# Pacing of the fp8 weight-rounding steps against the first token blocks of a fused retention and FFN kernel

A Trainium2 kernel in Tile, reviewed for correctness before it was run.

## The reference

~~~python
import numpy as np
import jax
import jax.numpy as jnp
def _softmax(x, axis=-1):
    return jax.nn.softmax(x, axis=axis)
def _gelu(x):
    return jax.nn.gelu(x, approximate=True)
def _silu(x):
    return jax.nn.silu(x)
def _sigmoid(x):
    return jax.nn.sigmoid(x)
def _layernorm(x, axis=-1, eps=1e-05):
    m = jnp.mean(x, axis=axis, keepdims=True)
    v = jnp.var(x, axis=axis, keepdims=True)
    return (x - m) / jnp.sqrt(v + eps)
def _scatter_add(tgt, idx, src, axis=0):
    return tgt.at[idx].add(src)
def _segment_sum(src, seg, n):
    return jax.ops.segment_sum(src, seg, n)
kernel_name = 'mk_sandwich_d1_jaxref_r4_2d3a0d'
def setup_inputs(seed: int=0):
    np.random.seed(seed)
    _w = jnp.asarray
    def _L0_attn_setup():
        import jax, jax.numpy as jnp
        import numpy as np
        D_MODEL = 512
        NHEAD = 16
        HEAD_DIM = D_MODEL // NHEAD
        B, L = (4, 1024)
        LN_EPS = 1e-05
        def _decay_lambda(beta):
            tiny = jnp.finfo(jnp.float32).tiny
            return jnp.clip(1.0 - jnp.power(2.0, -beta), tiny, 1.0 - 1e-09)
        def _retention_scan(v, lam):
            v_t = jnp.moveaxis(v, 1, 0)
            lam_b = lam[None, :, None]
            def step(state, vt):
                state = lam_b * state + vt
                return (state, state)
            init = jnp.zeros_like(v_t[0])
            _, out = jax.lax.scan(step, init, v_t)
            return jnp.moveaxis(out, 0, 1)
        def _layernorm(y, gamma, beta):
            mu = jnp.mean(y, axis=-1, keepdims=True)
            var = jnp.mean(jnp.square(y - mu), axis=-1, keepdims=True)
            return (y - mu) * jax.lax.rsqrt(var + LN_EPS) * gamma + beta
        key = jax.random.key(seed)
        ks = jax.random.split(key, 8)
        s = 1.0 / np.sqrt(D_MODEL)
        x = jax.random.normal(ks[0], (B, L, D_MODEL), dtype=jnp.float32)
        Wq = jax.random.uniform(ks[1], (D_MODEL, D_MODEL), jnp.float32, -s, s)
        Wv = jax.random.uniform(ks[2], (D_MODEL, D_MODEL), jnp.float32, -s, s)
        Wo = jax.random.uniform(ks[3], (D_MODEL, D_MODEL), jnp.float32, -s, s)
        Wg = jax.random.uniform(ks[4], (D_MODEL, D_MODEL), jnp.float32, -s, s)
        ln_gamma = jnp.ones((D_MODEL,), jnp.float32)
        ln_beta = jnp.zeros((D_MODEL,), jnp.float32)
        beta = 5.0 + 1.0 * (jnp.arange(NHEAD, dtype=jnp.float32) / float(NHEAD))
        return {'x': x, 'Wq': Wq, 'Wv': Wv, 'Wo': Wo, 'Wg': Wg, 'ln_gamma': ln_gamma, 'ln_beta': ln_beta, 'beta': beta}
    _L0_attn_in = _L0_attn_setup()
    def _L0_ffn_setup():
        import jax, jax.numpy as jnp
        import numpy as np
        B, S, H, I = (1, 64, 512, 1536)
        def _quantized_matmul(x, w, scale):
            wq = w.astype(jnp.float8_e4m3fn).astype(x.dtype)
            y = jnp.einsum('bsi,io->bso', x, wq)
            return y * scale
        key = jax.random.key(seed)
        ks = jax.random.split(key, 7)
        return {'x': jax.random.normal(ks[0], (B, S, H), dtype=jnp.float32), 'gate_w': jax.random.normal(ks[1], (H, I), dtype=jnp.float32) * 0.02, 'up_w': jax.random.normal(ks[2], (H, I), dtype=jnp.float32) * 0.02, 'down_w': jax.random.normal(ks[3], (I, H), dtype=jnp.float32) * 0.02, 'gate_scale': jax.random.uniform(ks[4], (I,), dtype=jnp.float32, minval=0.5, maxval=1.5), 'up_scale': jax.random.uniform(ks[5], (I,), dtype=jnp.float32, minval=0.5, maxval=1.5), 'down_scale': jax.random.uniform(ks[6], (H,), dtype=jnp.float32, minval=0.5, maxval=1.5)}
    _L0_ffn_in = _L0_ffn_setup()
    _d = {'L0_attn_x': _L0_attn_in['x'], 'L0_attn_Wq': _L0_attn_in['Wq'], 'L0_attn_Wv': _L0_attn_in['Wv'], 'L0_attn_Wo': _L0_attn_in['Wo'], 'L0_attn_Wg': _L0_attn_in['Wg'], 'L0_attn_ln_gamma': _L0_attn_in['ln_gamma'], 'L0_attn_ln_beta': _L0_attn_in['ln_beta'], 'L0_attn_beta': _L0_attn_in['beta'], 'L0_ffn_gate_w': _L0_ffn_in['gate_w'], 'L0_ffn_up_w': _L0_ffn_in['up_w'], 'L0_ffn_down_w': _L0_ffn_in['down_w'], 'L0_ffn_gate_scale': _L0_ffn_in['gate_scale'], 'L0_ffn_up_scale': _L0_ffn_in['up_scale'], 'L0_ffn_down_scale': _L0_ffn_in['down_scale']}
    _x0 = _d['L0_attn_x']
    _d['L0_attn_x'] = jax.random.normal(jax.random.fold_in(jax.random.key(seed), 1), (4, 1024, 512), dtype=_x0.dtype)
    del _x0
    return _d
def reference(L0_attn_x, L0_attn_Wq, L0_attn_Wv, L0_attn_Wo, L0_attn_Wg, L0_attn_ln_gamma, L0_attn_ln_beta, L0_attn_beta, L0_ffn_gate_w, L0_ffn_up_w, L0_ffn_down_w, L0_ffn_gate_scale, L0_ffn_up_scale, L0_ffn_down_scale):
    def _L0_attn_ref(x, Wq, Wv, Wo, Wg, ln_gamma, ln_beta, beta):
        import jax, jax.numpy as jnp
        import numpy as np
        D_MODEL = 512
        NHEAD = 16
        HEAD_DIM = D_MODEL // NHEAD
        B, L = (4, 1024)
        LN_EPS = 1e-05
        def _decay_lambda(beta):
            tiny = jnp.finfo(jnp.float32).tiny
            return jnp.clip(1.0 - jnp.power(2.0, -beta), tiny, 1.0 - 1e-09)
        def _retention_scan(v, lam):
            v_t = jnp.moveaxis(v, 1, 0)
            lam_b = lam[None, :, None]
            def step(state, vt):
                state = lam_b * state + vt
                return (state, state)
            init = jnp.zeros_like(v_t[0])
            _, out = jax.lax.scan(step, init, v_t)
            return jnp.moveaxis(out, 0, 1)
        def _layernorm(y, gamma, beta):
            mu = jnp.mean(y, axis=-1, keepdims=True)
            var = jnp.mean(jnp.square(y - mu), axis=-1, keepdims=True)
            return (y - mu) * jax.lax.rsqrt(var + LN_EPS) * gamma + beta
        Bsz, Ls, D = x.shape
        lam = _decay_lambda(beta)
        q = (x @ Wq.T).reshape(Bsz, Ls, NHEAD, HEAD_DIM)
        v = (x @ Wv.T).reshape(Bsz, Ls, NHEAD, HEAD_DIM)
        ret = _retention_scan(v, lam)
        out = (q * ret).reshape(Bsz, Ls, D)
        out = _layernorm(out, ln_gamma, ln_beta)
        g = jax.nn.silu(x @ Wg.T)
        out = out * g
        return out @ Wo.T
    def _L0_ffn_ref(x, gate_w, up_w, down_w, gate_scale, up_scale, down_scale):
        import jax, jax.numpy as jnp
        import numpy as np
        B, S, H, I = (1, 64, 512, 1536)
        def _quantized_matmul(x, w, scale):
            wq = w.astype(jnp.float8_e4m3fn).astype(x.dtype)
            y = jnp.einsum('bsi,io->bso', x, wq)
            return y * scale
        gate = jax.nn.silu(_quantized_matmul(x, gate_w, gate_scale))
        up = _quantized_matmul(x, up_w, up_scale)
        fuse = gate * up
        return _quantized_matmul(fuse, down_w, down_scale)
    x = L0_attn_x
    x = x + _layernorm(_L0_attn_ref(_layernorm(x, axis=-1), L0_attn_Wq, L0_attn_Wv, L0_attn_Wo, L0_attn_Wg, L0_attn_ln_gamma, L0_attn_ln_beta, L0_attn_beta), axis=-1)
    x = x + _layernorm(_L0_ffn_ref(_layernorm(x, axis=-1), L0_ffn_gate_w, L0_ffn_up_w, L0_ffn_down_w, L0_ffn_gate_scale, L0_ffn_up_scale, L0_ffn_down_scale), axis=-1)
    return x
~~~

## The kernel before

This version deadlocked:

~~~text
DeadlockException: Deadlock detected!
Tile x1nT_0_523 (needed by I-529, InstTensorCopy from kernel.py::62) is waiting for a slot of tag 'x1n' of pool 'big' (bufs=2); all of that tag's slots are held by scr_0_138, scr_1_139.
If the tiles on a line above must be live at the same time, raise bufs= for their tag or give some of them another tag.
  line 759, in kernel: with tile.TileContext(nc) as tc:
~~~

~~~python
import math
from contextlib import ExitStack
import concourse.bass as bass
import concourse.tile as tile
from concourse import mybir
from concourse.bass import ds, ts
from concourse.masks import make_identity
from concourse._compat import with_exitstack
F32 = mybir.dt.float32
I32 = mybir.dt.int32
F32R = mybir.dt.float32r
F8 = mybir.dt.float8e4
AF = mybir.ActivationFunctionType
ALU = mybir.AluOpType
P = 128
EPS = 1e-5
TINY = 2.0**-126
@with_exitstack
def retention_ffn_sandwich(
    ctx: ExitStack,
    tc: tile.TileContext,
    x: bass.AP,
    wqT: bass.AP,
    wvT: bass.AP,
    woT: bass.AP,
    wgT: bass.AP,
    gamma: bass.AP,
    lnb: bass.AP,
    beta: bass.AP,
    gate_w: bass.AP,
    up_w: bass.AP,
    down_w: bass.AP,
    gate_s: bass.AP,
    up_s: bass.AP,
    down_s: bass.AP,
    out: bass.AP,
    seq: int,
):
    nc = tc.nc
    NT, D = x.shape
    I = gate_w.shape[1]
    NC = D // P
    NI = I // P
    TB = 512
    NS = TB // P
    NB = NT // TB
    const = ctx.enter_context(tc.tile_pool(name="const", bufs=1))
    wpool = ctx.enter_context(tc.tile_pool(name="weights", bufs=1))
    xpool = ctx.enter_context(tc.tile_pool(name="x", bufs=2 * NS))
    big = ctx.enter_context(tc.tile_pool(name="big", bufs=1))
    work = ctx.enter_context(tc.tile_pool(name="work", bufs=2))
    small = ctx.enter_context(tc.tile_pool(name="small", bufs=3))
    dram = ctx.enter_context(tc.tile_pool(name="dram", bufs=2 * NS, space=bass.MemoryType.DRAM))
    ps_a = ctx.enter_context(tc.tile_pool(name="ps_a", bufs=2, space=bass.MemoryType.PSUM))
    ps_f = ctx.enter_context(tc.tile_pool(name="ps_f", bufs=2, space=bass.MemoryType.PSUM))
    ps_d = ctx.enter_context(tc.tile_pool(name="ps_d", bufs=1, space=bass.MemoryType.PSUM))
    class InOrder:
        def __init__(self, engine):
            self.engine = engine
        def __getattr__(self, name):
            op = getattr(self.engine, name)
            return lambda *args, **kwargs: tc.keep_in_program_order(op(*args, **kwargs))
    pe, dve, act, pool, sp = (
        InOrder(e) for e in (nc.tensor, nc.vector, nc.scalar, nc.gpsimd, nc.sync)
    )
    def load_x(t, s, queues):
        xt = xpool.tile([P, D], F32, tag="x", name=f"x_{t}_{s}")
        w = D // len(queues)
        for h, queue in enumerate(queues):
            queue.dma_start(xt[:, ts(h, w)], x[ds(t * TB + s * P, P), ts(h, w)])
        return xt
    x_first = [load_x(0, s, [sp, act]) for s in range(NS)]
    def load_const(src, cols, name):
        t = const.tile([P, cols], F32, tag=name, name=name)
        act.dma_start(t, src)
        return t
    def load_square(src, name):
        w = wpool.tile([P, NC, D], F32, tag=name, name=name)
        v = src.rearrange("(c p) f -> p c f", p=P)
        for h in range(2):
            sp.dma_start(w[:, 2 * h : 2 * h + 2, :], v[:, 2 * h : 2 * h + 2, :])
        return w
    beta_sb = load_const(beta, NC, "beta_sb")
    wv_sb = load_square(wvT, "wv_sb")
    wq_sb = load_square(wqT, "wq_sb")
    gamma_sb = load_const(gamma, NC, "gamma_sb")
    lnb_sb = load_const(lnb, NC, "lnb_sb")
    gs_sb = load_const(gate_s, NI, "gs_sb")
    us_sb = load_const(up_s, NI, "us_sb")
    ds_sb = load_const(down_s.to_broadcast([P, D]), D, "ds_sb")
    gate_sb = wpool.tile([P, NC, I], F32R, tag="gate_sb", name="gate_sb")
    up_sb = wpool.tile([P, NC, I], F32R, tag="up_sb", name="up_sb")
    down_sb = wpool.tile([P, NI, D], F32R, tag="down_sb", name="down_sb")
    gate_v = gate_w.rearrange("(c p) f -> p c f", p=P)
    up_v = up_w.rearrange("(c p) f -> p c f", p=P)
    down_v = down_w.rearrange("(c p) f -> p c f", p=P)
    PW = 2 * NC * P
    pieces = []
    for h in range(NI // 2):
        pieces += [
            (gate_sb[:, :, ts(h, 2 * P)], gate_v[:, :, ts(h, 2 * P)]),
            (up_sb[:, :, ts(h, 2 * P)], up_v[:, :, ts(h, 2 * P)]),
            (down_sb[:, ts(h, 2), :], down_v[:, ts(h, 2), :]),
        ]
    ident = const.tile([P, P], F32, tag="ident", name="ident")
    make_identity(nc, ident)
    mean_w = const.tile([P, P], F32, tag="mean_w", name="mean_w")
    dve.memset(mean_w, 1.0 / D)
    eps_sb = const.tile([P, 1], F32, tag="eps_sb", name="eps_sb")
    dve.memset(eps_sb, EPS)
    neg_low = const.tile([P, 1], F32, tag="neg_low", name="neg_low")
    dve.memset(neg_low, -(2.0**-6))
    low_unit = const.tile([P, 1], F32, tag="low_unit", name="low_unit")
    dve.memset(low_unit, 1.5 * 2.0**14)
    neg_max = const.tile([P, 1], F32, tag="neg_max", name="neg_max")
    dve.memset(neg_max, -448.0)
    nhalf = const.tile([P, NS], F32, tag="nhalf", name="nhalf")
    dve.memset(nhalf, -0.5)
    carry = const.tile([P, NC], F32, tag="carry", name="carry")
    NF = 2 * NI
    over = const.tile([P, NF], F32, tag="over", name="over")
    total = const.tile([P, 1], F32, tag="total", name="total")
    lam = const.tile([P, NC], F32, tag="lam", name="lam")
    def decay():
        act.activation(lam, beta_sb, AF.Exp, scale=-math.log(2.0))
        dve.tensor_scalar(lam, lam, -1.0, 1.0, ALU.mult, ALU.add)
        dve.tensor_scalar(lam, lam, TINY, 1.0, ALU.max, ALU.min)
    def scratch(n):
        t = big.tile([P, 4, PW], F32, tag="x1n", name=f"scr_{n}", bufs=2)
        return [(t[:, 2 * j, :], t[:, 2 * j + 1, :]) for j in range(2)]
    s0, s1 = scratch(0), scratch(1)
    NFIRST = 8
    places = [(s0, s1)[n % 2][n // 2 % 2] for n in range(NFIRST)]
    places += [s1[n % 2] for n in range(len(pieces) - NFIRST)]
    freed_by = [
        max((m for m in range(n) if places[m] is places[n]), default=None)
        for n in range(len(pieces))
    ]
    def as_dst(z, n):
        return z.rearrange("p (a b) -> p a b", a=pieces[n][0].shape[1])
    def load_piece(n):
        sp.dma_start(as_dst(places[n][0], n), pieces[n][1])
    def round_weights():
        def unit(n):
            w, c = places[n]
            dve.tensor_scalar(c.bitcast(I32), w.bitcast(I32), 0x7F800000, None, ALU.bitwise_and)
            open_units.append(c)
        def finish(n):
            w, c = places[n]
            units()
            dve.tensor_tensor(w, w, c, ALU.add)
            yield
            dve.tensor_tensor(pieces[n][0], as_dst(w, n), as_dst(c, n), ALU.subtract)
            for m in range(n + 1, len(pieces)):
                if freed_by[m] == n:
                    load_piece(m)
            yield
        unit(0)
        yield
        for n in range(len(pieces)):
            early = n + 1 < NFIRST
            if not early:
                yield from finish(n)
            if n + 1 < len(pieces):
                unit(n + 1)
                yield
            if early:
                yield from finish(n)
    open_units = []
    rounding = round_weights()
    def units():
        while open_units:
            c = open_units.pop(0)
            act.activation(c, c, AF.Relu, bias=neg_low)
            act.activation(c, c, AF.Identity, scale=1.5 * 2.0**20, bias=low_unit)
    def rounds(n, now=True):
        for _ in range(n):
            next(rounding, None)
            if now:
                units()
    def find_over():
        k = 0
        for j in range(4):
            for w in (gate_sb, up_sb, down_sb):
                v = w[:, ts(j, NI // 4), :] if w is down_sb else w[:, :, ts(j, I // 4)]
                for sign in (1.0, -1.0):
                    tag = "ret" if k >= 6 else "xn"
                    seen = work.tile(list(v.shape), F8, tag=tag, name=f"seen_{k}")
                    act.activation(
                        seen, v.bitcast(F32), AF.Relu, bias=neg_max, scale=sign,
                        accum_out=over[:, k : k + 1], saturate=False,
                    )
                    k += 1
                    yield
    search = find_over()
    def pass_over():
        dve.reduce_sum(total, over, mybir.AxisListType.X)
        po = ps_tile("over_all")
        pe.matmul(po[:, :1], mean_w, total, start=True, stop=True)
        dve.tensor_scalar(total, po[:, :1], 3e38, 3e38, ALU.mult, ALU.mult)
        dve.tensor_scalar(total, total, 0.0, None, ALU.mult)
        dve.tensor_scalar(ds_sb, ds_sb, total, None, ALU.add)
    def stats(src, mv):
        st = small.tile([P, 6], F32, tag="st", name="st")
        dve.bn_stats(st, src)
        dve.bn_aggr(mv, st)
    def rstd_in_place(var, n):
        pool.tensor_scalar(var, var, EPS, 1.0, ALU.add, ALU.mult)
        pool.tensor_tensor(var, var, nhalf[:, :n], ALU.pow)
    def moments(src):
        mv = small.tile([P, 2], F32, tag="mv", name="mv")
        stats(src, mv)
        rstd_in_place(mv[:, 1:2], 1)
        return mv
    def center_scale(dst, src, mv):
        dve.tensor_scalar(dst, src, mv[:, 0:1], mv[:, 1:2], ALU.subtract, ALU.mult)
    def project(po, w, col, parts, tokens=slice(None)):
        for c in range(NC):
            for h, part in enumerate(parts):
                pe.matmul(
                    po[:, tokens], w[:, c, ts(col, P)], part[:, c, tokens],
                    start=(c == 0 and h == 0), stop=(c == NC - 1 and h == len(parts) - 1),
                )
    homes = {"pa": ps_a, "pf": ps_f, "pd0": ps_d, "pd1": ps_d, "pd2": ps_d, "pd3": ps_d}
    def ps_tile(name, home="pa"):
        return homes[home].tile([P, TB], F32, tag=home, name=name)
    def turn(src, name):
        pt = ps_a.tile([P, NC, P], F32, tag="pa", name=name)
        for c in range(NC):
            pe.transpose(pt[:, c, :], src[:, ts(c, P)], ident)
        return pt
    class Retention:
        def __init__(self, t, xt=None):
            self.t = t
            self.xt = xt or [load_x(t, s, [sp]) for s in range(NS)]
            self.mv = small.tile([P, NS, 2], F32, tag="mv4", name=f"mv4_{t}", bufs=2)
            self.pv, self.pq, self.pg, self.ret, self.g = {}, {}, {}, {}, {}
            self.po, self.mvo, self.x1n, self.kept = {}, {}, {}, {}
        def stats(self, s):
            stats(self.xt[s], self.mv[:, s, :])
        def rstd(self, s=None):
            if s is None:
                rstd_in_place(self.mv[:, :, 1], NS)
            else:
                rstd_in_place(self.mv[:, s, 1:2], 1)
        def new_xnT(self):
            self.xnT = big.tile([P, NC, TB], F32, tag="xnT", name=f"xnT_{self.t}")
        def shift(self):
            mean, rstd = self.mv[:, :, 0], self.mv[:, :, 1]
            pool.tensor_scalar(mean, mean, -1.0, 1.0, ALU.mult, ALU.mult)
            pool.tensor_tensor(mean, mean, rstd, ALU.mult)
        def norm_x(self, s, shifted=False):
            tag, bufs = ("tok", 4) if self.t < 2 else ("xn", 2)
            xn = work.tile([P, D], F32, tag=tag, name=f"xn_{self.t}_{s}", bufs=bufs)
            if shifted:
                mean, rstd = self.mv[:, s, 0:1], self.mv[:, s, 1:2]
                act.activation(xn, self.xt[s], AF.Identity, bias=mean, scale=rstd)
            else:
                center_scale(xn, self.xt[s], self.mv[:, s, :])
            self.x1n[s] = xn
        def turn_x(self, s):
            act.copy(self.xnT[:, :, ts(s, P)], turn(self.x1n.pop(s), f"ptx_{self.t}_{s}"))
        def v(self, c, home="pa", tokens=slice(None)):
            if c not in self.pv:
                self.pv[c] = ps_tile(f"pv_{self.t}_{c}", home)
            project(self.pv[c], wv_sb, c, [self.xnT], tokens)
        def scan(self, c):
            home = big if self.t == 1 and c > 1 else work
            tag, bufs = ("fuse", 3) if home is big else ("ret", 2)
            self.ret[c] = ret = home.tile([P, TB], F32, tag=tag, name=f"ret_{self.t}_{c}", bufs=bufs)
            first = (self.t * TB) % seq == 0
            dve.tensor_tensor_scan(
                ret,
                lam[:, c : c + 1].to_broadcast([P, TB]),
                self.pv.pop(c),
                0.0 if first else carry[:, c : c + 1],
                ALU.mult,
                ALU.add,
            )
            dve.tensor_copy(carry[:, c : c + 1], ret[:, TB - 1 : TB])
        def q(self, c, home="pa"):
            self.pq[c] = ps_tile(f"pq_{self.t}_{c}", home)
            project(self.pq[c], wq_sb, c, [self.xnT])
        def y_of(self, c):
            if c == 0:
                self.y = big.tile([P, NC, TB], F32, tag="y", name=f"y_{self.t}")
                self.sum = work.tile([P, TB], F32, tag="rstd", name=f"ysum_{self.t}", bufs=1)
            y = self.y
            dve.tensor_tensor(y[:, c, :], self.pq.pop(c), self.ret.pop(c), ALU.mult)
            if c == 1:
                pool.tensor_tensor(self.sum, y[:, 0, :], y[:, 1, :], ALU.add)
            elif c > 1:
                pool.tensor_tensor(self.sum, self.sum, y[:, c, :], ALU.add)
        def mean(self):
            self.mu = ps_tile(f"mu_{self.t}")
            pe.matmul(self.mu, mean_w, self.sum, start=True, stop=True)
        def center(self):
            y = self.y
            self.sum = work.tile([P, TB], F32, tag="rstd", name=f"sqsum_{self.t}", bufs=1)
            for c in range(NC):
                dve.tensor_tensor(y[:, c, :], y[:, c, :], self.mu, ALU.subtract)
                if c == 0:
                    act.activation(self.sum, y[:, 0, :], AF.Square)
                else:
                    sq = work.tile([P, TB], F32, tag="ret", name=f"sq_{self.t}_{c}")
                    act.activation(sq, y[:, c, :], AF.Square)
                    pool.tensor_tensor(self.sum, self.sum, sq, ALU.add)
        def var(self):
            var = ps_tile(f"var_{self.t}")
            pe.matmul(var, mean_w, self.sum, start=True, stop=True)
            self.sum = work.tile([P, TB], F32, tag="rstd", name=f"rstd_{self.t}", bufs=1)
            act.activation(self.sum, var, AF.Sqrt, bias=eps_sb)
        def rstd_y(self):
            dve.reciprocal(self.sum, self.sum)
        def gate(self, c, home="pa"):
            self.pg[c] = ps_tile(f"pg_{self.t}_{c}", home)
            project(self.pg[c], wg_sb, c, [self.xnT])
        def silu(self, c):
            home = big if self.t == 0 and c == 3 else work
            tag = "fuse" if home is big else "sg"
            self.g[c] = home.tile([P, TB], F32, tag=tag, name=f"g_{self.t}_{c}", bufs=3)
            act.activation(self.g[c], self.pg.pop(c), AF.Silu)
        def g_of(self, c, home="pa"):
            self.gate(c, home)
            self.silu(c)
        def z(self, c):
            y = self.y
            dve.scalar_tensor_tensor(
                y[:, c, :], y[:, c, :], gamma_sb[:, c : c + 1], self.sum, ALU.mult, ALU.mult
            )
            dve.scalar_tensor_tensor(
                y[:, c, :], y[:, c, :], lnb_sb[:, c : c + 1], self.g.pop(c), ALU.add, ALU.mult
            )
        def o(self, s, home="pa"):
            self.po[s] = ps_tile(f"po_{self.t}_{s}", home)
            for c in range(NC):
                pe.matmul(
                    self.po[s], self.y[:, c, ts(s, P)], wo_sb[:, c, :],
                    start=(c == 0), stop=(c == NC - 1),
                )
        def o_moments(self, s):
            self.mvo[s] = moments(self.po[s])
        def x1_of(self, s):
            self.x1n[s] = work.tile([P, D], F32, tag="tok", name=f"x1n_{self.t}_{s}", bufs=4)
            center_scale(self.x1n[s], self.po.pop(s), self.mvo[s])
            pool.tensor_tensor(self.xt[s], self.xt[s], self.x1n[s], ALU.add)
            self.kept[s] = dram.tile([P, D], F32, tag="kept", name=f"kept_{self.t}_{s}")
            sp.dma_start(self.kept[s], self.xt[s])
        def x1_moments(self, s):
            self.mvo[s] = moments(self.xt[s])
        def x1n_of(self, s):
            center_scale(self.x1n[s], self.xt[s], self.mvo.pop(s))
        def turn_x1n(self, s):
            if s == 0:
                self.x1nT = big.tile(
                    [P, 2, NC, TB], F32R, tag="x1n", name=f"x1nT_{self.t}", bufs=2
                )
                self.pt = {}
            self.pt[s] = turn(self.x1n.pop(s), f"pt1_{self.t}_{s}")
            act.copy(self.x1nT[:, 0, :, ts(s, P)], self.pt[s])
        def rest_of(self, s):
            hi, lo = self.x1nT[:, 0, :, ts(s, P)], self.x1nT[:, 1, :, ts(s, P)]
            dve.tensor_tensor(lo, self.pt.pop(s), hi, ALU.subtract)
    class Ffn:
        def __init__(self, a):
            self.t, self.kept = a.t, a.kept
            self.parts = [a.x1nT[:, 0, :, :], a.x1nT[:, 1, :, :]]
            self.f, self.g = {}, {}
            self.last = self.t == NB - 1
            self.lag = 4 if self.last else 2
            if self.last:
                self.more = [
                    big.tile([P, 2, 2, TB], F32R, tag=tag, name=f"more_{tag}") for tag in ("xnT", "y")
                ]
        def gate(self, i):
            pg = ps_f.tile([P, TB], F32, tag="pf", name=f"pfg_{self.t}_{i}")
            project(pg, gate_sb, i, self.parts)
            self.g[i] = work.tile([P, TB], F32, tag="sg", name=f"gate_{self.t}_{i}", bufs=3)
            act.activation(self.g[i], pg, AF.Silu, scale=gs_sb[:, i : i + 1])
        def up(self, i):
            self.pu = ps_f.tile([P, TB], F32, tag="pf", name=f"pfu_{self.t}_{i}")
            project(self.pu, up_sb, i, self.parts)
        def fuse(self, i):
            g = self.g[i]
            dve.scalar_tensor_tensor(g, self.pu, us_sb[:, i : i + 1], g, ALU.mult, ALU.mult)
            k = i % 7
            if self.last and k > 2:
                f = self.more[(k - 3) // 2][:, (k - 3) % 2, :, :]
            else:
                f = big.tile([P, 2, TB], F32R, tag="fuse", name=f"fuse_{self.t}_{i}", bufs=3)
            act.copy(f[:, 0, :], g)
            self.f[i] = f
        def rest(self, i):
            f = self.f[i]
            dve.tensor_tensor(f[:, 1, :], self.g.pop(i), f[:, 0, :], ALU.subtract)
        def sums(self):
            self.pds = [ps_tile(f"pd_{self.t}_{s}", f"pd{s}") for s in range(NS)]
        def down(self, i, tokens=None):
            f = self.f[i]
            for s in range(NS) if tokens is None else tokens:
                for h in range(2):
                    pe.matmul(
                        self.pds[s], f[:, h, ts(s, P)], down_sb[:, i, :],
                        start=(i == 0 and h == 0), stop=(i == NI - 1 and h == 1),
                    )
        def fetch(self):
            self.x1 = []
            for s in range(NS):
                x1 = xpool.tile([P, D], F32, tag="x", name=f"x1_{self.t}_{s}")
                sp.dma_start(x1, self.kept[s])
                self.x1.append(x1)
            self.d = [None] * NS
            self.mv = small.tile([P, NS, 2], F32, tag="mv4", name=f"mvd_{self.t}", bufs=2)
        def scale(self, s):
            self.d[s] = work.tile([P, D], F32, tag="tok", name=f"d_{self.t}_{s}", bufs=4)
            dve.tensor_tensor(self.d[s], self.pds[s], ds_sb, ALU.mult)
        def stats(self, s):
            stats(self.d[s], self.mv[:, s, :])
        def rstd(self, s=None):
            if s is None:
                rstd_in_place(self.mv[:, :, 1], NS)
            else:
                rstd_in_place(self.mv[:, s, 1:2], 1)
        def norm(self, s):
            center_scale(self.d[s], self.d[s], self.mv[:, s, :])
        def add(self, s, engine=pool):
            engine.tensor_tensor(self.d[s], self.d[s], self.x1[s], ALU.add)
            if self.t == 0:
                late[s] = dram.tile([P, D], F32, tag="late", name=f"late_{s}", bufs=NS)
                sp.dma_start(late[s], self.d[s])
            else:
                self.store(s)
        def store(self, s):
            sp.dma_start(out[ds(self.t * TB + s * P, P), :], self.d[s])
    late = {}
    def fetch_late():
        for s in range(NS):
            d = work.tile([P, D], F32, tag="tok", name=f"late_{s}", bufs=4)
            sp.dma_start(d, late[s])
            late[s] = d
    def store_late():
        for s in range(NS):
            act.activation(late[s], late[s], AF.Identity, bias=total)
            sp.dma_start(out[ds(s * P, P), :], late[s])
    def warm(n):
        for _ in range(n):
            pe.matmul(idle, mean_w, mean_w, start=True, stop=True)
    idle = ps_d.tile([P, P], F32, tag="pd0", name="idle")
    for n in range(4):
        load_piece(n)
    wg_sb = load_square(wgT, "wg_sb")
    a = Retention(0, x_first)
    a.new_xnT()
    warm(14)
    early, later = slice(0, TB // 2), slice(TB // 2, TB)
    a.stats(0)
    a.rstd(0)
    for s in range(NS):
        if s + 1 < NS:
            a.stats(s + 1)
            a.rstd(s + 1)
        a.norm_x(s)
        a.turn_x(s)
        if s == 0:
            warm(4)
        if s == 1:
            warm(2)
            a.v(0, "pf", early)
        if s == 3:
            a.v(1, "pf", early)
    decay()
    b = Retention(1)
    wo_sb = load_square(woT, "wo_sb")
    a.v(0, "pf", later)
    a.scan(0)
    rounds(2)
    a.v(1, "pf", later)
    a.scan(1)
    a.q(0)
    a.y_of(0)
    rounds(2)
    a.q(1)
    a.y_of(1)
    rounds(2)
    a.v(2, "pf")
    a.scan(2)
    rounds(2)
    a.q(2)
    a.y_of(2)
    rounds(2)
    a.v(3, "pf")
    a.scan(3)
    rounds(1)
    b.stats(0)
    a.q(3)
    a.y_of(3)
    for s in range(1, NS):
        b.stats(s)
    b.rstd()
    b.shift()
    rounds(1)
    a.g_of(0, "pf")
    rounds(2)
    a.g_of(1, "pf")
    for s in range(NS):
        b.norm_x(s, True)
    a.mean()
    a.center()
    a.g_of(2, "pf")
    rounds(2)
    a.gate(3, "pf")
    rounds(3)
    a.var()
    a.rstd_y()
    b.new_xnT()
    for s in range(NS):
        b.turn_x(s)
    a.silu(3)
    b.v(0, "pf")
    a.z(0)
    b.v(1, "pf")
    a.z(1)
    a.z(2)
    b.v(2)
    a.z(3)
    b.scan(0)
    a.o(0, "pd0")
    b.scan(1)
    rounds(1)
    b.scan(2)
    a.o(1, "pd1")
    a.o_moments(0)
    rounds(1)
    a.x1_of(0)
    a.o_moments(1)
    a.x1_moments(0)
    a.o(2, "pd2")
    a.x1_of(1)
    a.x1n_of(0)
    a.turn_x1n(0)
    a.o(3, "pd3")
    a.o_moments(2)
    a.x1_moments(1)
    a.rest_of(0)
    a.x1_of(2)
    a.x1n_of(1)
    a.turn_x1n(1)
    b.v(3, "pf")
    a.o_moments(3)
    a.x1_moments(2)
    a.rest_of(1)
    a.x1_of(3)
    a.x1n_of(2)
    a.turn_x1n(2)
    b.q(0, "pf")
    b.scan(3)
    a.x1_moments(3)
    a.rest_of(2)
    b.y_of(0)
    a.x1n_of(3)
    a.turn_x1n(3)
    b.q(1)
    a.rest_of(3)
    b.y_of(1)
    rounds(1)
    left = [(3, 1), (2, 2), (1, 3), (2, 2), (1, 3), (2, 2), (1, 3), (3, 0)]
    look = [2, 2, 2, 0, 2, 3, 3, 2, 2, 2, 2, 2]
    l = None
    for t in range(NB):
        f, n = Ffn(a), None
        for i in range(NI):
            (f if i else l).rest((i - 1) % NI) if i or l else None
            if t == 0 and i < len(left):
                rounds(left[i][0], now=False)
            if l and i == 0:
                l.fetch()
            if l and i == 2:
                for s in range(NS if b else NS // 2):
                    l.scale(s)
            if l and not b and i == 3:
                for s in range(NS // 2, NS):
                    l.scale(s)
            if l and b and i == 3:
                l.norm(0)
                l.add(0)
                l.norm(1)
                l.add(1)
            if l and not b and i in (6, 7):
                for s in range(2 * i - 12, 2 * i - 10):
                    l.norm(s)
                    l.add(s)
            if n and i == 7:
                n.stats(2)
                n.stats(3)
                n.rstd()
                if t == 0:
                    n.shift()
                n.new_xnT()
            if b and i == 5:
                b.z(0)
            if b and i >= 9:
                b.rest_of(i - 9)
            if b and i >= 8:
                b.x1_moments(i - 8)
            f.gate(i)
            units()
            for _ in range(look[i] // 2 if t == 1 else 0):
                next(search)
            if b and t == 0 and i < 2:
                b.q(i + 2)
                b.y_of(i + 2)
            if b and t > 0 and i < 3:
                b.v(i + 1)
                b.scan(i + 1)
            if l and b and i == 2:
                l.stats(0)
                l.stats(1)
            if b and i == 3:
                b.mean()
                b.center()
                b.g_of(0)
            if b and i == 4:
                b.var()
                b.g_of(1)
                b.rstd_y()
            if b and i == 5:
                b.g_of(2)
                b.z(1)
            if b and i == 6:
                b.g_of(3)
                b.z(2)
            if b and 7 <= i <= 10:
                b.o(i - 7)
            if b and i >= 8:
                b.x1n_of(i - 8)
            if b and 7 <= i <= 10:
                b.o_moments(i - 7)
            if n and i == 11:
                n.v(0)
                n.scan(0)
            if b and i >= 8 and (n or i < 11):
                b.turn_x1n(i - 8)
            f.up(i)
            f.fuse(i)
            if t == 0 and i < len(left):
                rounds(left[i][1], now=False)
                units()
            for _ in range((look[i] + 1) // 2 if t == 1 else 0):
                next(search)
            if l and b and i == 2:
                l.stats(2)
                l.stats(3)
                l.rstd()
            if l and not b and i in (4, 5):
                l.stats(2 * i - 8)
                l.stats(2 * i - 7)
                if i == 5:
                    l.rstd()
            if l and b and i == 3:
                l.norm(2)
                l.add(2)
                l.norm(3)
                l.add(3)
            if b and t > 0 and i < 3:
                b.q(i + 1)
                b.y_of(i + 1)
            if b and i == 6:
                b.z(3)
            if n and i == 6:
                n.stats(0)
                n.stats(1)
            if b and 7 <= i <= 10:
                b.x1_of(i - 7)
            if n and 7 <= i <= 10:
                n.norm_x(i - 7, t == 0)
            if b and not n and i == 11:
                b.turn_x1n(3)
            if b and i == 11:
                b.rest_of(3)
            if n and i == 11:
                n.q(0)
                n.y_of(0)
            if i == f.lag:
                f.sums()
            if i >= f.lag:
                f.down(i - f.lag)
            elif l and i < 2:
                l.down(NI - 2 + i)
            if n and 7 <= i <= 10:
                n.turn_x(i - 7)
            if b and i == 5 and t + 2 < NB:
                n = Retention(t + 2)
            if t == 2 and i == 1:
                pass_over()
            if t == 2 and i == 4:
                fetch_late()
            if t == 2 and i == 5:
                store_late()
        l, a, b = f, b, n
    l.fetch()
    l.rest(NI - 1)
    steps = range(NI - l.lag, NI)
    for i in steps[:-1]:
        l.down(i, [0])
    for i in steps[:-1]:
        l.down(i, [1])
    for s in range(NS):
        for i in steps[-1:] if s < 2 else steps:
            l.down(i, [s])
    for s in range(NS):
        l.scale(s)
        l.stats(s)
        l.rstd(s)
        if s == 1:
            l.norm(0)
        if s == 2:
            l.norm(1)
            l.add(0)
        if s == 3:
            l.norm(2)
            l.add(1)
    l.norm(3)
    l.add(2)
    l.add(3, dve)
def kernel(**inputs):
    import numpy as _np
    import concourse.bacc as _bacc
    from concourse.bass_utils import run_bass_kernel_spmd as _run
    def given(name):
        return _np.asarray(inputs[name])
    def by_partition(a):
        return a.reshape(-1, P).T
    x = given("L0_attn_x")
    B, L, D = x.shape
    beta = given("L0_attn_beta")
    laid = {
        "x": x.reshape(B * L, D),
        "wqT": given("L0_attn_Wq").T,
        "wvT": given("L0_attn_Wv").T,
        "woT": given("L0_attn_Wo").T,
        "wgT": given("L0_attn_Wg").T,
        "gamma": by_partition(given("L0_attn_ln_gamma")),
        "lnb": by_partition(given("L0_attn_ln_beta")),
        "beta": by_partition(_np.repeat(beta, D // beta.shape[0])),
        "gate_w": given("L0_ffn_gate_w"),
        "up_w": given("L0_ffn_up_w"),
        "down_w": given("L0_ffn_down_w"),
        "gate_s": by_partition(given("L0_ffn_gate_scale")),
        "up_s": by_partition(given("L0_ffn_up_scale")),
        "down_s": given("L0_ffn_down_scale").reshape(1, D),
    }
    nc = _bacc.Bacc("TRN2", target_bir_lowering=False, num_devices=1)
    arrays, args = {}, []
    for name, a in laid.items():
        a = _np.ascontiguousarray(a)
        arrays[f"in_{name}"] = a
        args.append(nc.dram_tensor(f"in_{name}", a.shape, mybir.dt.from_np(a.dtype), kind="ExternalInput").ap())
    out = nc.dram_tensor("out_0", (B * L, D), F32, kind="ExternalOutput").ap()
    with tile.TileContext(nc) as tc:
        retention_ffn_sandwich(tc, *args, out, L)
    r = _run(nc, [arrays], core_ids=[0])
    return r.results[0]["out_0"].reshape(B, L, D)
~~~

## The change

The kernel rounds the FFN weights to the fp8 e4m3 grid on chip, one piece at a time, through two scratch tiles that share a tag with the transposed FFN inputs. The rounding is a generator whose steps are dealt out between the attention work of block 0 and the first FFN iterations. The change moves one step earlier in the prelude, adds one before the block loop, and redistributes the remaining steps in `left`. The first scratch tile is then finished before block 0's transposed input needs its slot, and every piece is rounded before its matmul.

~~~diff
--- before.py
+++ after.py
@@ -499,9 +499,9 @@
     b.rstd()
     b.shift()
     rounds(1)
     a.g_of(0, "pf")
-    rounds(2)
+    rounds(3)
     a.g_of(1, "pf")
     for s in range(NS):
         b.norm_x(s, True)
     a.mean()
@@ -561,10 +561,10 @@
     a.turn_x1n(3)
     b.q(1)
     a.rest_of(3)
     b.y_of(1)
-    rounds(1)
-    left = [(3, 1), (2, 2), (1, 3), (2, 2), (1, 3), (2, 2), (1, 3), (3, 0)]
+    rounds(2)
+    left = [(1, 3), (3, 1), (2, 2), (1, 3), (3, 1), (2, 2), (1, 3), (2, 0)]
     look = [2, 2, 2, 0, 2, 3, 3, 2, 2, 2, 2, 2]
     l = None
     for t in range(NB):
         f, n = Ffn(a), None
~~~

## The check

The check is the build for the chip, then a run in the instruction-level simulator with its race detector on. The run must end, and the outputs must be finite and agree with the reference within bounds. The ways it can end:

A. it passes
B. a data race: two accesses to the same memory (SBUF, PSUM or DRAM) that nothing orders, a PSUM bank conflict among them
C. a semaphore race: a wait that different increments can meet, or an increment or clear that is not ordered with a wait and can change what the wait sees
D. deadlock or hang: instructions wait on each other for ever, whether the build finds the cycle, the simulator stops, or the run times out
E. NaN or inf turns up in an output or on the way
F. wrong values: finite, but they differ from the reference by more than the check allows
G. a read of memory that was never written or still holds another tile's data, or an access out of bounds
H. the build refuses the kernel: no space, an operand or instruction that the hardware rules do not allow, or a check of the builder such as low-precision accumulation
I. the chip stops the program with an error

## The review, before the run

**Model.** Compute and DMA go through `InOrder`, so each engine keeps trace order and data dependencies point forward in the trace. A cycle can arise only where a tile's first write precedes, in the trace, the last access of the tile whose slot it needs. The two questions are therefore slot lifetimes and whether each weight piece is written before it is read.

**Generator length.** There are 18 pieces and `NFIRST = 8`.
- Step 1 is `unit(0)`.
- For n = 0..6 there are three steps each: `unit(n+1)`, add, subtract. Subtract n is step 4+3n, so subtract 6 is step 22.
- For n ≥ 7 the add comes first and subtract n is step 24+3(n-7). Subtract 17 is step 54, the last.

**Tag `x1n`, bufs=2 (least trusted place).** Pieces 8 to 17 all use `s1`, so `scr_0` is last touched by subtract 6, step 22.
- Prelude rounds before `a.turn_x1n(0)` are 2+2+2+2+2+1+1+3+2+3+1+1 = 22. The old count was 21, which explains the reported deadlock. Subtract 6 is now traced before the first write of `x1nT_0`, with no slack.
- `scr_1` ends at step 54. After the prelude's `rounds(2)` the count is 24, and `left` sums to 30, giving 54 at the start of i=7. `x1nT_1` is first written by `b.turn_x1n(0)` at i=8, so its slot is free.
- The old schedule totalled 53 and would have left the last `down_sb` piece unwritten. The new one reaches it.
- `x1nT_2` at t=1, i=8 takes the slot of `x1nT_0`, which is finished at t=0, i=11.

**Weights written before they are read, t=0.** Counts after the first `rounds` of i=0..7 are 25, 31, 34, 37, 43, 46, 49, 54.
- Gate pieces 0, 3, 6, 9, 12, 15 finish at steps 4, 13, 22, 30, 39, 48, before i=0, 2, 4, 6, 8, 10.
- Up pieces 1, 4, 7, 10, 13, 16 finish at 7, 16, 24, 33, 42, 51. The tightest early case is `up(4)`, needing step 24, which is done before the loop.
- Down pieces finish at 10, 19, 27, 36, 45, 54. `down(4)` runs at i=6 and `down(10)` runs at t=1, i=0. All are in time.

**Scratch reuse.** `load_piece(m)` is issued after the subtract of `freed_by[m]`. Early `unit(n+1)` uses the other scratch tile. `finish` calls `units()` before its add, so deferring with `now=False` cannot skip the ACT work.

**Other tags, which the earlier deadlock could have masked.**
- `fuse` (3): `ret_1_2` is freed by `y_of(2)` before `fuse(0)`, and `ret_1_3` by `y_of(3)` before `fuse(1)`. At most three are live afterwards, including the carried 10 and 11.
- `sg` (3): it peaks at exactly three at i=4, 5 and 6.
- `tok` (4): `xn_1` is turned before `a.x1_of(0)`. Late tiles are fetched at i=4, after the i=3 stores, and finish at i=5.
- `x` (8): `Retention(t+2)` loads only after the older four are dead.
- `y`, `xnT`, `rstd` (1 each): the last reader always precedes the next first write, including the `more_*` tiles at t=7.
- PSUM: 2+2+4 banks. `pa` peaks at two, with `pt` freed by `rest_of`. `pd*` is scaled before the next `down(0)`.

**Search.** `look` sums to 24, matching the 24 yields, and every column of `over` is written before `pass_over` at t=2.

**Numerics.** The constant 1.5·2^20·max(2^e, 2^-6) gives three mantissa bits and the 2^-9 subnormal step. The add and subtract perform nearest rounding. FFN inputs are split into high and remainder parts. The overflow term is zero for these weights. `carry` is replaced by 0.0 at each sequence start.

**Space.** SBUF comes to about 207.8 KiB against the roughly 208 KiB that the Trainium skill's SBUF page calls usable. This is very tight, but the change does not alter it, and the earlier build got as far as scheduling.

Chances: A 87%, B 1%, C 1%, D 4%, E 1%, F 2%, G 2%, H 2%, I 0%.
Forecast: A

## The result

The version passed the check.

## Why

The risk here was one slot handover and one step count, and the earlier build's deadlock report helps decide the first.

**The handover of `scr_0` to `x1nT_0`.** Tag `x1n` has `bufs=2`, and both slots start with `scr_0` and `scr_1`. `x1nT_0` is first written by the copy in `a.turn_x1n(0)`. Pieces 8 to 17 all live in `s1`, so `scr_0` ends with the subtract of piece 6, which is step 22 of the generator.

- In the version before, the prelude calls ahead of `a.turn_x1n(0)` added up to 21, so step 21, the add of piece 6, was the last one traced.
- Step 22 came from the `rounds(1)` after `b.y_of(1)`. In code order the waiter, the ACT copy, stood first. Then came `a.rest_of(0)` on VectorE, which reads what that copy writes. The holder's last access, the subtract, came after that on the same in-order engine.
- The copy waited for the slot, the slot for the subtract, the subtract for `rest_of(0)`, and `rest_of(0)` for the copy. The report names that tile, that tag and both holders.
- With `rounds(3)` after `a.g_of(0, "pf")` the sum is 22, so the subtract precedes the copy in the trace and the cycle is gone. There is no spare step.

**The handover of `scr_1` to `x1nT_1`.** The last subtract is step 54. The prelude now gives 24 and `left` gives 30, so step 54 is traced at the top of i=7 of t=0. `b.turn_x1n(0)` comes at i=8. Had the step slipped behind `b.rest_of(0)` at i=9, the same shape of cycle would have come back (not run).

**Every piece rounded, and in time.** The old steps added up to 21 + 1 + 31 = 53, one short, so `down_sb` would have missed piece 17. That build never got far enough to show it (not run). The new total is exactly 54. The counts after the first `rounds` of i=0 to 7 are 25, 31, 34, 37, 43, 46, 49 and 54. `up(4)` needs step 24, `gate(6)` step 30 and `down(4)`, traced at i=6, step 27. All are met.

**Units put off by `now=False`.** `finish` calls `units()` before its add, so moving steps between the two columns of `left` cannot skip the ScalarE work on `c`.

**Other tags.** The report named only `x1n`, and other tags could have been hidden behind it. The pass settles that: the build placed every tile, and the simulator ran to the end without a race or a stale read.

**What stays open.** By count, the single step added in `rounds(3)` would have been enough. With the old `rounds(1)` and the old `left` the total is 22 + 1 + 31 = 54, and each weight is still in time (not run). On that count the rest of the change is pacing, and no timing is shown. The pass gives no error margin. The overflow path through `find_over` and `pass_over` runs, but the given weights, scaled by 0.02, should never reach 448, so its NaN-producing case is not tested.

## On a chip

A simulator pass does not show how ScalarE's table approximations or the split `float32r` matmuls come out on silicon. The Trainium skill's ScalarE page on activation LUTs gives exp and sqrt loose error budgets and advises measuring; nothing shown bounds the `float32r` error or gives a run time.

## The review in hindsight

The forecast was right. The deciding step was to number the generator's yields, find `scr_0`'s last access at step 22, and add up the prelude calls to 22 new against 21 old. That one count explained the reported deadlock and showed it gone, and the review rightly marked the place as having no slack.

The second useful step was to carry the count to the end: 54 new against 53 old, checked against each gate, up and down piece. A version that only cured the deadlock could otherwise have read a piece of `down_sb` that was never written.

The review also went through the other tags, on the ground that a build which stops at the first deadlock says nothing about later ones.

One small gap, without effect on the forecast: it did not separate the two halves of the change. The step added in `rounds(3)` alone already brings the total to 54, so the new `left` and `rounds(2)` are not needed for completeness.

## What to carry to other kernels

When work is dealt out in steps from a generator, number its yields and find the step that holds each scratch tile's last access. Check that this step is traced before the first write of the tile that takes over the slot: if it stands behind an instruction on the same in-order engine that writes or reads that new tile, a cycle results. Also compare the total steps dealt out with the total yields, because a shortfall can leave an output unwritten without any error where the steps are dealt. After a deadlock fix, recheck the other tags as well, since the earlier report need not name every one.
